# A change to a kernel

A Trainium2 kernel in raw Bass. Each change is traced through the code before it is run; then its result is given, and at the end why.

## The inputs

From the reference program:

~~~python
kernel_name = 'mk_flamingo_gated_d2_seqx_r8_6d8ba3'
~~~

The reference program's inputs, by name, type and shape:

~~~text
x: float32 [16, 128, 128]
ctx_1024: float32 [16, 77, 128]
g_xattn: float32 [2]
g_ffn: float32 [2]
L0_xattn_Wq: float32 [128, 128]
L0_xattn_bq: float32 [128]
L0_xattn_Wk: float32 [128, 128]
L0_xattn_bk: float32 [128]
L0_xattn_Wv: float32 [128, 128]
L0_xattn_bv: float32 [128]
L0_xattn_Wo: float32 [128, 128]
L0_xattn_bo: float32 [128]
L0_ffn_norm1_w: float32 [128]
L0_ffn_norm2_w: float32 [128]
L0_ffn_wq: float32 [128, 128]
L0_ffn_wk: float32 [128, 128]
L0_ffn_wv: float32 [128, 128]
L0_ffn_wo: float32 [128, 128]
L0_ffn_router_w: float32 [128, 8]
L0_ffn_sh_gate: float32 [128, 256]
L0_ffn_sh_up: float32 [128, 256]
L0_ffn_sh_down: float32 [256, 128]
L0_ffn_e_gate: float32 [8, 128, 256]
L0_ffn_e_up: float32 [8, 128, 256]
L0_ffn_e_down: float32 [8, 256, 128]
L1_xattn_w_sim: float32 [384]
L1_xattn_b_sim: float32 [1]
L1_xattn_W_qv: float32 [512, 128]
L1_xattn_b_qv: float32 [128]
L1_ffn_Wg: float32 [16, 128]
L1_ffn_We_gate: float32 [16, 64, 128]
L1_ffn_We_up: float32 [16, 64, 128]
L1_ffn_We_down: float32 [16, 128, 64]
L1_ffn_Ws_gate: float32 [256, 128]
L1_ffn_Ws_up: float32 [256, 128]
L1_ffn_Ws_down: float32 [128, 256]
L1_ffn_Wsg: float32 [1, 128]
~~~

## The kernel

This version passes the check below. Parts that the changes do not touch are left out, as marked.

~~~python
from contextlib import ExitStack
import concourse.bass as bass
from concourse import mybir
F32 = mybir.dt.float32
BF16 = mybir.dt.bfloat16
F32R = mybir.dt.float32r
I32 = mybir.dt.int32
U32 = mybir.dt.uint32
ALU = mybir.AluOpType
ACT = mybir.ActivationFunctionType
AX = mybir.AxisListType
P = 128
B = 16
D = 128
H = 16
DH = D // H
TC = 77
L = TC // H
NK = L * H
G = 4
GB = B // G
GT = GB * P
SCALE = float(DH) ** -0.5
LN_EPS = 1e-5
# ... lines 25 to 33 stand in the diff
PIECE = 32
LAG = 3
def build(nc, a, out):
    NC0 = E0 * F0 // P
    NC1 = E1 * F1 // P
    TURNS = [(0, 4), (4, 8), (8, 10)]
# ... lines 40 to 44 left out
    with ExitStack() as ctx:
# ... lines 46 to 49 left out
        PS = ctx.enter_context(nc.psum_tensor("PS", [P, 8, 512], F32))
        X = sb("X", [P, B, D])
        Z = sb("Z", [P, B, D])
        ctx_nat = sb("ctx_nat", [TC, B, D])
        ctx_t = sb("ctx_t", [P, B, TC])
        stats = sb("stats", [P, B, 6])
        mean, var, rstd, nmr, r2 = (sb(n, [P, B]) for n in ("mean", "var", "rstd", "nmr", "r2"))
        t_a, t_b, t_c = (sb(n, [P, B]) for n in ("t_a", "t_b", "t_c"))
        identf = sb("identf", [P, P])
        identb = sb("identb", [P, P], BF16)
        hmask = sb("hmask", [P, H])
# ... lines 61 to 64 left out
        bo_r = sb("bo_r", [P, D])
        bqv_r = sb("bqv_r", [P, D])
        tgb = sb("tgb", [P, D])
        bsim_c = sb("bsim_c", [P, 1])
        wqv = sb("wqv", [P, 4, D])
        wr0 = sb("wr0", [P, E0])
        wr1_nat = sb("wr1_nat", [E1 + 1, D])
# ... lines 72 to 75 left out
        XG = sb("XG", [P, GB, D])
        XGT = sb("XGT", [P, GT])
        HG1 = sb("HG1", [P, GB, D])
        work = [sb(f"work{k}", [P, GT]) for k in range(6)]
# ... lines 80 to 101 left out
        with ExitStack() as early:
            def sbe(name, shape, dt=F32):
                return early.enter_context(nc.sbuf_tensor(name, shape, dt))
            w_nat = sbe("w_nat", [P, 4, D])
            w_t = sbe("w_t", [P, 4, D])
            QA = work[0]
            KA4 = sbe("KA4", [P, GB, NK])
            VA4 = sbe("VA4", [P, GB, NK])
            V2 = work[1][:, 0:2 * D].rearrange("p (b d) -> p b d", b=2)
            mxA = sbe("mxA", [P, GB, H])
            PA = sbe("PA", [P, GB, L, H])
            PAT = work[2][:, 0:2 * P]
            wqkv = sbe("wqkv", [P, 3 * D])
            wo = sbe("wo", [P, D])
            XNB = [sbe(f"XNB{u}", [P, D]) for u in range(2)]
            XNT = [sbe(f"XNT{u}", [P, D]) for u in range(2)]
            T32 = sbe("T32", [P, 2, D])
            QS = [sbe(f"QS{u}", [P, H, SLOT], BF16) for u in range(2)]
            KS = [sbe(f"KS{u}", [P, H, SLOT], BF16) for u in range(2)]
            KT = [[sbe(f"KT{u}{v}", [P, H // 2, P], BF16) for v in range(2)] for u in range(2)]
# ... lines 122 to 132 stand in the diff
        W1H = [sb(f"W1H_{k}", [P, NC1 + 2, P], F32R) for k in KINDS]
        W1L = [sb(f"W1L_{k}", [P, NC1 + 2, P], F32R) for k in KINDS]
        WH, WL = [W0H, W1H], [W0L, W1L]
        BC, SG, HH = work[0:2], work[2:4], work[4:6]
        HHI = [sb(f"HHI{u}", [P, GT], F32R) for u in range(LAG)]
        HLO = [sb(f"HLO{u}", [P, GT], F32R) for u in range(LAG)]
# ... lines 139 to 148 left out
        def stage(name, **by):
            made = {}
            for eng, names in by.items():
                for n in names.split():
                    made[n] = sem(f"{name}_{n}")
                    at_one[eng].append(made[n])
            return made
        x_in, ctx_in, small_in, wa_in, wb_in, wr_in, wqv_in = (
            sem(n) for n in ("x_in", "ctx_in", "small_in", "wa_in", "wb_in", "wr_in", "wqv_in"))
        raw_in = [sem(f"raw_in{k}") for k in range(6)]
        halved = sem("halved")
        turn_ps, turn_hi, turn_lo = sem("turn_ps"), sem("turn_hi"), sem("turn_lo")
        consts, pool_c, dve_c = sem("consts"), sem("pool_c"), sem("dve_c")
        tg_ready, pre_ps, pre_sb = sem("tg_ready"), sem("pre_ps"), sem("pre_sb")
# ... lines 163 to 169 stand in the diff
        r_chain = [sem(f"r{m}_chain") for m in range(2)]
        m_sem = stage("m", pe="bc g u down yn", act="bc_sb silu hi yt", dve="hid lo yx x st", pool="scaled")
        c_sem = stage("c", pe="t s bt at bbt hq hc o", act="xt exp bexp at_sb hq_sb",
                      dve="xn e3 mx a bb bc hcr xh wb xu x", pool="cg xb")
        c_chain = sem("c_chain")
        ln_chain, m_ln = sem("ln_chain"), sem("m_ln")
# ... lines 176 to 181 left out
        def mixtures(eng, chunks, first_steps, matching):
# ... lines 183 to 187 left out
            with eng.Fori(0, G - 2) as i:
# ... lines 189 to 196 left out
        def is_last(g):
            return isinstance(g, int) and g == G - 1
# ... lines 199 to 203 left out
        def row(ap, n):
            return ap.rearrange("(a n) -> a n", a=1).broadcast_to([n, ap.shape[0]])
        def col(ap):
            return ap.rearrange("(n a) -> n a", a=1)
        @block.sync
        def _(sp):
            sp.dma_start(X[:], a["x"].rearrange("b s d -> s b d")).then_inc(x_in, 16)
            sp.dma_start(ctx_nat[:], a["ctx_1024"].rearrange("b s d -> s b d")).then_inc(ctx_in, 16)
            for i, n in enumerate(("Wq", "Wk", "Wv", "Wo")):
# ... lines 213 to 219 stand in the diff
                if k == 2:
                    sp.wait_ge(halved, 1)
                if n == "down":
                    sp.dma_start(r[:, 0:NC0, :], a["L0_ffn_e_down"].rearrange("e (c f) d -> f (e c) d", c=F0 // P)).then_inc(raw_in[k], 16)
                    sp.dma_start(r[:, NC0:NC0 + 2, :], a["L0_ffn_sh_down"].rearrange("(c f) d -> f c d", f=P)).then_inc(raw_in[k], 16)
                else:
                    sp.dma_start(r[:, 0:NC0, :].rearrange("d (e f) c -> d e (f c)", e=E0),
                                 a["L0_ffn_e_" + n].rearrange("e d f -> d e f")).then_inc(raw_in[k], 16)
                    sp.dma_start(r[:, NC0:NC0 + 2, :].rearrange("d a c -> d (a c)"), a["L0_ffn_sh_" + n]).then_inc(raw_in[k], 16)
            sp.dma_start(wr1_nat[0:E1, :], a["L1_ffn_Wg"]).then_inc(wr_in, 16)
            sp.dma_start(wr1_nat[E1:E1 + 1, :], a["L1_ffn_Wsg"]).then_inc(wr_in, 16)
            sp.dma_start(wqv[:], a["L1_xattn_W_qv"].rearrange("(k d) n -> d k n", d=D)).then_inc(wqv_in, 16)
            for k, n in enumerate(KINDS):
                r = raw[(k + 1) % 2]
                if k < 2:
                    sp.wait_ge(halved, k + 2)
                else:
                    sp.wait_ge(turn_ps, 3)
                if n == "down":
                    sp.dma_start(r[:, 0:NC1, :].rearrange("d c (a f) -> d (c a) f", a=2),
                                 a["L1_ffn_We_down"].rearrange("e d f -> d e f")).then_inc(raw_in[3 + k], 16)
                    sp.dma_start(r[:, NC1:NC1 + 2, :].rearrange("d a f -> d (a f)"), a["L1_ffn_Ws_down"]).then_inc(raw_in[3 + k], 16)
                else:
                    sp.dma_start(r[:, 0:NC1, :], a[f"L1_ffn_We_{n}"].rearrange("(c a) f d -> (a f) c d", a=2)).then_inc(raw_in[3 + k], 16)
                    sp.dma_start(r[:, NC1:NC1 + 2, :], a[f"L1_ffn_Ws_{n}"].rearrange("(c f) d -> f c d", f=P)).then_inc(raw_in[3 + k], 16)
            for g in range(G):
                sp.wait_ge(m_sem["x"], G + g + 2)
                sp.dma_start(out[g * GB:(g + 1) * GB].rearrange("b s d -> s b d"), X[:, g * GB:(g + 1) * GB, :]).then_inc(out_done, 16)
            sp.wait_ge(out_done, 16 * G)
        @block.gpsimd
        def _(pool):
            for s in at_one["pool"]:
                pool.sem_inc(s, 1)
            n = [0]
            def step(ins):
                n[0] += 1
                ins.then_inc(pool_c, 1)
                pool.wait_ge(pool_c, n[0])
            step(pool.memset(identf[:], 0.0))
            step(pool.affine_select(out=identf[:], in_=identf[:], compare_op=ALU.not_equal, fill=1.0, base=0,
                                    pattern=[[-1, P]], channel_multiplier=1))
            step(pool.tensor_copy(identb[:], identf[:]))
            step(pool.memset(hmask[:], 1.0))
            step(pool.affine_select(out=hmask[:], in_=hmask[:], compare_op=ALU.is_ge, fill=0.0, base=0,
# ... lines 264 to 270 stand in the diff
                step(pool.memset(KS[u][:].bitcast(F32), 0.0))
                pool.memset(KS[u][:, :, 48:50], 1.0)
                pool.memset(KT[u][0][:].bitcast(F32), 0.0)
                pool.memset(KT[u][1][:].bitcast(F32), 0.0)
            step(pool.memset(CS[:].bitcast(F32), 0.0))
# ... lines 276 to 279 left out
            step(pool.memset(sel1[:].bitcast(F32), 0.0))
            step(pool.tensor_copy(iota_e[:], iota_i[:]))
            for p in range(3):
                step(pool.affine_select(out=sel0[:], in_=sel0[:], compare_op=ALU.not_equal, fill=1.0,
                                        base=-PIECE * p, pattern=[[-1, E0], [0, P]], channel_multiplier=1))
                step(pool.affine_select(out=sel1[:, 0:NC1, :].rearrange("p c (a f) -> p c a f", a=2),
# ... lines 286 to 288 left out
                step(pool.affine_select(out=sel1[:, NC1, :], in_=sel1[:, NC1, :],
# ... lines 290 to 292 left out
            for k in range(3):
                pool.wait_ge(raw_in[k], 32)
                step(pool.tensor_copy(W0H[k][:], raw[k % 2][:]))
                pool.tensor_tensor(W0L[k][:], raw[k % 2][:], W0H[k][:].bitcast(F32), ALU.subtract).then_inc(halved, 1)
            with pool.Fori(0, B // 2) as i:
# ... lines 298 to 301 left out
            def low_tokens(m, g):
                pool.wait_ge(r_sem[m]["ht"], g * 2 + 3)
                at = bass.ds(g * GT, GT)
                pool.tensor_tensor(H2L[:, at], HT[m][side(m, g)][:], H2H[:, at].bitcast(F32), ALU.subtract).then_inc(r_sem[m]["low"], 1)
            for g in range(G):
                low_tokens(0, g)
            def chunks(m, g, inserts):
                n, per = NCH[m], MOE[m]["per"]
                base = g * n + OFF[m][0]
                for c in range(n):
                    if c < NSC[m]:
# ... lines 313 to 315 left out
                        pool.tensor_tensor(SG[c % 2][:], SG[c % 2][:], BC[e % 2][:], ALU.mult).then_inc(m_sem["scaled"], 1)
                    for f in inserts.get(c, ()):
                        f()
            def matching(g):
                def context(j):
                    pool.wait_ge(c_sem["hq"], g + 1)
                    pool.tensor_copy(CG[:, j:j + 2, :], ctx_nat[:, bass.ds(g * GB + j, 2), :]).then_inc(c_sem["cg"], 1)
                def bias(j):
                    pool.wait_ge(c_sem["xn"], g + 2)
                    Xg = X[:, bass.ds(g * GB + j, 2), :]
                    pool.tensor_tensor(Xg, Xg, tgb[:].unsqueeze(1).broadcast_to([P, 2, D]), ALU.add).then_inc(c_sem["xb"], 1)
# ... lines 327 to 330 left out
        def _(act):
            smalls = [(gates[:, 0:2], row(a["g_xattn"], P)), (gates[:, 2:4], row(a["g_ffn"], P)),
                      (bq_c[:], col(a["L0_xattn_bq"])), (bk_c[:], col(a["L0_xattn_bk"])), (bv_c[:], col(a["L0_xattn_bv"])),
                      (bo_r[:], row(a["L0_xattn_bo"], P)), (n1w[:], col(a["L0_ffn_norm1_w"])), (n2w[:], col(a["L0_ffn_norm2_w"])),
                      (w1_c[:], col(a["L1_xattn_w_sim"][0:D])), (w2s[:], col(a["L1_xattn_w_sim"][D:2 * D])),
                      (w3s[:], col(a["L1_xattn_w_sim"][2 * D:3 * D])), (bsim_c[:], row(a["L1_xattn_b_sim"], P)),
# ... lines 337 to 339 left out
            for s in at_one["act"]:
                act.sem_inc(s, 1)
# ... lines 342 to 344 left out
            act.activation(w_t[:].rearrange("p a b -> p (a b)"), PS[:, 0, :], ACT.Copy).then_inc(pre_sb, 1)
            for k in range(4):
                act.wait_ge(pre_ps, 2 + k)
                act.activation(ctx_t[:, 4 * k:4 * k + 4, :], PS[:, 1 + k, 0:4 * TC].rearrange("p (a b) -> p a b", a=4),
                               ACT.Copy).then_inc(pre_sb, 1)
            def attention_in(g):
                act.wait_ge(a_sem["t"], g + 2)
                act.wait_ge(a_sem["kv"], g + 1)
                act.activation(XGT[:], PS[:, 0, :], ACT.Copy).then_inc(a_sem["xt"], 1)
            def attention_out(g):
                act.wait_ge(a_sem["d"], g + 2)
                act.activation(PA[:], PA[:], ACT.Exp, scale=SCALE).then_inc(a_sem["e"], 1)
                act.wait_ge(a_sem["pt"], g + 2)
                act.wait_ge(a_sem["y"], g + 1)
                act.activation(PAT, PS[:, 5, 0:2 * P], ACT.Copy).then_inc(a_sem["pt_sb"], 1)
            attention_in(0)
            with act.Fori(0, G - 1) as g:
# ... lines 362 to 364 left out
            def slot(s, u0):
                def batch(k):
                    return s + k, (u0 + k) % 2
                def ok(k):
                    return not isinstance(s, int) or 0 <= s + k < B
# ... lines 370 to 378 stand in the diff
                if ok(3):
                    b, u = batch(3)
                    act.wait_ge(b_sem["t"], b + 2)
                    act.activation(XNT[u][:], PS[:, 4, 3 * D:4 * D], ACT.Copy, scale=n1w[:]).then_inc(b_sem["xt"], 1)
                if ok(0):
                    exp(0, 3)
                if ok(1):
                    b, u = batch(1)
                    act.wait_ge(b_sem["qm_t"], b + 2)
                    act.activation(QM[u][:].rearrange("p c s -> p (c s)"), PS[:, 5, :].bitcast(BF16), ACT.Copy).then_inc(b_sem["qm_sb"], 1)
                if ok(2):
# ... lines 390 to 399 stand in the diff
                    b, u = batch(3)
                    act.wait_ge(b_sem["t32"], b + 2)
                    if not (isinstance(b, int) and b < 2):
                        act.wait_ge(b_sem["qm_t"], b)
                    act.activation(QS[u][:, :, 0:24].rearrange("p h (c d) -> p h c d", c=3),
                                   T32[:, 0, :].rearrange("p (h d) -> p h d", h=H).unsqueeze(2).broadcast_to([P, H, 3, DH]),
                                   ACT.Copy).then_inc(b_sem["h"], 1)
                    act.activation(KS[u][:, :, 16:40].rearrange("p h (c d) -> p h c d", c=3),
# ... lines 408 to 419 stand in the diff
                if m == 1:
                    act.wait_ge(R["lg"], g + 1)
                    act.wait_ge(R["low"], g + 1)
                elif g >= 2:
                    act.wait_ge(R["lg"], g)
                    act.wait_ge(R["low"], g)
                scale = {"scale": n2w[:]} if m == 0 else {}
                act.activation(HT[m][side(m, g)][:], PS[:, RB[m][side(m, g)], :], ACT.Copy, **scale).then_inc(R["ht"], 1)
                act.activation(H2H[:, bass.ds(g * GT, GT)], PS[:, RB[m][side(m, g)], :], ACT.Copy, **scale).then_inc(R["ht"], 1)
# ... lines 429 to 433 left out
            act.activation(LG[:, :, 0:E0], LG[:, :, 0:E0], ACT.Exp).then_inc(R["e1"], 1)
            act.wait_ge(R["e2"], 2)
            act.activation(wsel[:, :, 1], wsel[:, :, 1], ACT.Exp).then_inc(R["e2"], 1)
            for k in range(2):
                act.wait_ge(R["ct"], k + 2)
                act.activation(CWT[:, k * 1024:(k + 1) * 1024], PS[:, 2 + k, :].bitcast(BF16), ACT.Copy).then_inc(R["ct_sb"], 1)
            S = m_sem
            def chunks(m, g, inserts):
                n, per = NCH[m], MOE[m]["per"]
                base = g * n + OFF[m][0]
                start = isinstance(g, int) and m == 0 and g == 0
                def leading(k):
# ... lines 446 to 448 left out
                    act.activation(HHI[turn_of(m, g, k)][:], HH[k % 2][:], ACT.Copy).then_inc(S["hi"], 1)
                for c in range(n):
                    if first_of_expert(m, c):
# ... lines 452 to 454 left out
                        act.activation(BC[e % 2][:], PS[:, 4, :], ACT.Copy).then_inc(S["bc_sb"], 1)
# ... lines 456 to 464 left out
            def out_t(m, g):
# ... lines 466 to 468 left out
                act.activation(YT[:], PS[:, 6, :], ACT.Copy).then_inc(S["yt"], 1)
            def turn(t):
                def go():
                    act.wait_ge(turn_ps, t + 1)
                    if t == 9:
                        act.activation(wr1[:], PS[:, TB[t % 2], 0:E1 + 1], ACT.Copy).then_inc(turn_hi, 1)
                    else:
                        c0, c1 = TURNS[t % 3]
                        act.activation(W1H[t // 3][:, c0:c1, :], PS[:, TB[t % 2], 0:(c1 - c0) * P].rearrange("p (c f) -> p c f", f=P),
                                       ACT.Copy).then_inc(turn_hi, 1)
                return go
            def matching(g):
                def xt():
                    act.wait_ge(c_sem["t"], g + 2)
                    act.wait_ge(c_sem["o"], g + 1)
                    act.activation(XGT[:], PS[:, 7, :], ACT.Copy).then_inc(c_sem["xt"], 1)
                def exps():
                    act.wait_ge(c_sem["mx"], g + 2)
                    for j in range(GB):
                        act.activation(AM[:, j, :], PS[:, 7, j * TC:(j + 1) * TC], ACT.Exp, bias=nmx[:, j:j + 1],
                                       accum_out=suma[:, j:j + 1]).then_inc(c_sem["exp"], 1)
                def bexp():
                    act.wait_ge(c_sem["bt"], g * 2 + 3)
                    act.activation(BB[0:GB, :], PS[0:GB, 5, 0:P], ACT.Exp, bias=bm[:], accum_out=bs[:, 0:1]).then_inc(c_sem["bexp"], 1)
                def at_sb():
                    act.wait_ge(c_sem["at"], g + 2)
                    act.activation(AMT, PS[0:TC, 7, :], ACT.Copy).then_inc(c_sem["at_sb"], 1)
                def hq_sb():
                    act.wait_ge(c_sem["hq"], g + 2)
                    act.activation(HQ, PS[:, 7, :], ACT.Copy).then_inc(c_sem["hq_sb"], 1)
                def rexp():
                    act.wait_ge(r_sem[1]["e1"], g * 2 + 2)
                    act.activation(LG[:, 0:GB, :], LG[:, 0:GB, :], ACT.Exp).then_inc(r_sem[1]["e1"], 1)
                def ct_sb():
                    act.wait_ge(r_sem[1]["ct"], g + 2)
                    act.activation(CWT[:, bass.ds(g * GT, GT)], PS[:, 5, 0:GT // 2].bitcast(BF16), ACT.Copy).then_inc(r_sem[1]["ct_sb"], 1)
# ... lines 505 to 511 left out
            act.activation(HHI[(every - 1) % LAG][:], HH[1][:], ACT.Copy).then_inc(S["hi"], 1)
            out_t(1, G)
        @block.vector
        def _(dve):
# ... lines 516 to 553 left out
            for s in at_one["dve"]:
                dve.sem_inc(s, 1)
# ... lines 556 to 567 left out
            def norm(g):
# ... lines 569 to 584 left out
            def values_out(g):
                dve.wait_ge(a_sem["v2"], g + 2)
                dve.wait_ge(a_sem["y"], g + 1)
                dve.tensor_tensor(V2, PS[:, 3, 0:2 * D].rearrange("p (b d) -> p b d", b=2),
                                  bo_r[:].unsqueeze(1).broadcast_to([P, 2, D]), ALU.add).then_inc(a_sem["v2_sb"], 1)
            def less_row_maximum(g):
# ... lines 591 to 593 left out
                A(dve.tensor_reduce(mxA[:], S4.rearrange("p (b l h) -> p b h l", b=GB, h=H), AX.X, ALU.max))
                dve.wait_ge(a_sem["pt"], g + 1)
                dve.tensor_tensor(PA[:], S4.rearrange("p (b l h) -> p b l h", b=GB, h=H),
                                  mxA[:].unsqueeze(2).broadcast_to([P, GB, L, H]), ALU.subtract).then_inc(a_sem["d"], 1)
            def probabilities(g):
                dve.wait_ge(a_sem["e"], g + 2)
                A(dve.tensor_reduce(mxA[:], PA[:].rearrange("p b l h -> p b h l"), AX.X, ALU.add))
                A(dve.reciprocal(mxA[:], mxA[:]))
                dve.tensor_tensor(PA[:], PA[:], mxA[:].unsqueeze(2).broadcast_to([P, GB, L, H]), ALU.mult).then_inc(a_sem["p"], 1)
            def attended(g):
                dve.wait_ge(a_sem["y"], g + 2)
                Xg = X[:, bass.ds(g * GB, GB), :]
                for u in range(2):
                    Xu = Xg.rearrange("p (k u) d -> p k u d", u=2)[:, :, u, :]
                    ins = dve.scalar_tensor_tensor(out=Xu, in0=PS[:, 6 + u, 0:2 * D].rearrange("p (b d) -> p b d", b=2),
                                                   scalar=tg[:, 0:1], in1=Xu, op0=ALU.mult, op1=ALU.add)
# ... lines 610 to 614 left out
            norm(0)
            queries_keys_values(0)
            values_out(0)
            with dve.Fori(0, G - 1) as g:
                norm(g + 1)
# ... lines 620 to 630 left out
            lnc(dve.tensor_tensor(t_a[:], rstd[:], rstd[:], ALU.mult))
            lnc(dve.tensor_tensor(t_c[:], t_a[:], var[:], ALU.mult))
            rsqrt(r2[:], t_c[:], RMS_EPS)
            PER = 6
            Bc = Chain(b_chain, PER)
            def slot(s, u0):
                def batch(k):
                    return s + k, (u0 + k) % 2
                def ok(k):
                    return not isinstance(s, int) or 0 <= s + k < B
                def rowmax(k, j):
                    b, u = batch(k)
# ... lines 643 to 645 left out
                if ok(1):
# ... lines 647 to 649 left out
                    b, u = batch(1)
                    dve.wait_ge(b_sem["max"], b * 4 + 5)
                    dve.wait_ge(b_sem["q_t"], b + 2)
# ... lines 653 to 655 left out
                if ok(2):
                    b, u = batch(2)
                    Bc.begin(b)
                    dve.wait_ge(b_sem["h"], b * 2 + 3)
                    q, k = T32[:, 0, :].rearrange("p (h d) -> p h d", h=H), T32[:, 1, :].rearrange("p (h d) -> p h d", h=H)
                    Bc(dve.tensor_tensor(q, q, QS[u][:, :, 0:8], ALU.subtract), 1)
                    Bc(dve.tensor_tensor(k, k, KS[u][:, :, 16:24], ALU.subtract), 1)
                    Bc(dve.tensor_copy(QS[u][:, :, 32:48].rearrange("p h (c d) -> p h c d", c=2),
                                       q.unsqueeze(2).broadcast_to([P, H, 2, DH])), 1)
                    Bc(dve.tensor_copy(KS[u][:].rearrange("p h (c d) -> p h c d", c=2)[:, :, :, 8:16],
                                       k.unsqueeze(2).broadcast_to([P, H, 2, DH])), 1)
                    Bc(dve.memset(QS[u][:, :, 48:50], 0.0), 1)
                    Bc(dve.tensor_tensor(QS[u][:, :, 24:32], q, QS[u][:, :, 32:40], ALU.subtract), 1)
                    dve.tensor_tensor(KS[u][:, :, 0:8], k, KS[u][:, :, 8:16], ALU.subtract).then_inc(b_sem["split"], 1)
                    Bc.end()
                if ok(3):
                    b, u = batch(3)
                    dve.wait_ge(b_sem["qkv"], b + 2)
                    if not (isinstance(b, int) and b == 0):
# ... lines 675 to 682 stand in the diff
                    dve.wait_ge(b_sem["k_t"], b + 2)
                    src = PS[:, 6, :].bitcast(BF16)
                    dve.tensor_copy(KT[u][0][0:64].rearrange("p c s -> p (c s)"), src[0:64, :])
# ... lines 686 to 697 stand in the diff
                        dve.wait_ge(b_sem["t"], b)
                        dve.wait_ge(b_sem["z0"], b)
                    normalise(XNB[u][:], b).then_inc(b_sem["xn"], 1)
                if ok(2):
                    rowmax(2, 0)
                if ok(0):
                    b, u = batch(0)
                    dve.wait_ge(b_sem["wo"], b + 2)
                    dve.wait_ge(b_sem["z0"], b + 2)
                    dve.tensor_tensor(Z[:, b, :], PS[:, 7, 360:488], Z[:, b, :], ALU.add).then_inc(b_sem["z"], 1)
# ... lines 708 to 719 stand in the diff
            lnc(dve.tensor_tensor(t_c[:], t_c[:], var[:], ALU.add))
            rsqrt(r2[:], t_c[:], RMS_EPS)
            def less_maximum(m, C, nb):
                R, E = r_sem[m], (E0, E1)[m]
                EW = E + m
                LGb, LGm, tb = LG[:, 0:nb, 0:EW], LG[:, 0:nb, 0:E], first(t_b, nb)
                wide = tb.unsqueeze(2).broadcast_to([P, nb, E])
                C(dve.tensor_copy(LGb, PS[:, LB[m], 0:nb * EW].rearrange("p (b e) -> p b e", b=nb)))
                C(dve.tensor_reduce(tb, LGm, AX.X, ALU.max))
                if m == 1:
                    C(dve.tensor_scalar(LG[:, 0:nb, E1:E1 + 1], LG[:, 0:nb, E1:E1 + 1], -1.0, None, ALU.mult))
                dve.tensor_tensor(LGm, LGm, wide, ALU.subtract).then_inc(R["e1"], 1)
            def two_largest(m, g, C, nb):
                R, E = r_sem[m], (E0, E1)[m]
                EW = E + m
                LGm, PRm, tb = LG[:, 0:nb, 0:E], PR[:, 0:nb, 0:E], first(t_b, nb)
                wide = tb.unsqueeze(2).broadcast_to([P, nb, E])
                dve.wait_ge(R["e1"], g * 2 + 3)
                C(dve.tensor_reduce(tb, LGm, AX.X, ALU.add))
                C(dve.reciprocal(tb, tb))
                C(dve.tensor_tensor(PRm, LGm, wide, ALU.mult))
# ... lines 741 to 749 left out
            def weights_of_two(m, g, C, nb):
                R, E = r_sem[m], (E0, E1)[m]
                tb = first(t_b, nb)
                w0, w1, p0, p1 = wsel[:, 0:nb, 0], wsel[:, 0:nb, 1], top[:, 0:nb, 0], top[:, 0:nb, 1]
                if m == 0:
# ... lines 755 to 757 left out
                    C(dve.reciprocal(w0, tb))
                    C(dve.tensor_tensor(w1, w1, w0, ALU.mult))
                else:
                    C(dve.tensor_tensor(tb, p0, p1, ALU.add))
                    C(dve.reciprocal(tb, tb))
                    C(dve.tensor_tensor(w0, p0, tb, ALU.mult))
                    C(dve.tensor_tensor(w1, p1, tb, ALU.mult))
                dve.wait_ge(consts, 2)
                io = iota_e[:, 0:E].unsqueeze(1).broadcast_to([P, nb, E])
                cm, ct = comb[:, 0:nb, 0:E], combt[:, 0:nb, 0:E]
                C(dve.tensor_tensor(cm, io, topf[:, 0:nb, 0:1].broadcast_to([P, nb, E]), ALU.is_equal))
                C(dve.tensor_tensor(cm, cm, wsel[:, 0:nb, 0:1].broadcast_to([P, nb, E]), ALU.mult))
                C(dve.tensor_tensor(ct, io, topf[:, 0:nb, 1:2].broadcast_to([P, nb, E]), ALU.is_equal))
                C(dve.tensor_tensor(ct, ct, wsel[:, 0:nb, 1:2].broadcast_to([P, nb, E]), ALU.mult))
                C(dve.tensor_tensor(cm, cm, ct, ALU.add))
            def in_pieces(m, g, C, nb):
                R, E = r_sem[m], (E0, E1)[m]
                EW = E + m
                if m == 1:
                    sg = comb[:, 0:nb, E1:E1 + 1]
                    C(dve.tensor_scalar(sg, LG[:, 0:nb, E1:E1 + 1], 1.0, None, ALU.add))
                    C(dve.reciprocal(sg, sg))
                dve.wait_ge(R["ct"], g + 1)
# ... lines 781 to 791 left out
            for g in range(G):
                if g >= 2:
                    dve.wait_ge(R["t"], g)
                for j in range(GB):
                    b = g * GB + j
                    ins = dve.tensor_scalar(HG[0][g % 2][:, j, :], Z[:, b, :], r2[:, bass.ds(b, 1)], None, ALU.mult)
# ... lines 798 to 806 left out
            def chunks(m, g, inserts):
# ... lines 808 to 816 left out
                for c in range(n):
# ... lines 818 to 824 left out
                    dve.tensor_tensor(HH[c % 2][:], PS[:, 2 + c % 2, :], SG[c % 2][:], ALU.mult).then_inc(S["hid"], 1)
# ... lines 826 to 831 left out
            def ffn_input(g):
                Xg = X[:, g * GB:(g + 1) * GB, :]
                dve.scalar_tensor_tensor(out=Xg, in0=Z[:, g * GB:(g + 1) * GB, :], scalar=tg[:, 2:3], in1=Xg,
                                         op0=ALU.mult, op1=ALU.add).then_inc(S["yx"], 1)
            def residual(m, g):
# ... lines 837 to 840 left out
                at = (g - 1) * GB if not (m == 1 and of_first) else (G - 1) * GB
                Xg = X[:, bass.ds(at, GB), :]
                dve.scalar_tensor_tensor(out=Xg, in0=PS[:, 7, :].rearrange("p (b d) -> p b d", b=GB),
                                         scalar=tg[:, 2:3] if of_first else tg[:, 3:4], in1=Xg,
                                         op0=ALU.mult, op1=ALU.add).then_inc(S["x"], 1)
                if of_first:
# ... lines 847 to 850 left out
                    ins.then_inc(S["st"], 1)
# ... lines 852 to 861 left out
            def matching(g):
# ... lines 863 to 867 left out
                def norm_a(i=g):
                    dve.wait_ge(S["st"], 1 + (min(i + 1, G) if isinstance(i, int) else i + 1))
# ... lines 870 to 878 left out
                def e3():
                    dve.wait_ge(c_sem["xt"], g + 2)
                    dve.wait_ge(c_sem["s"], g + 1)
                    dve.wait_ge(c_sem["o"], g + 1)
                    dve.tensor_scalar(E3T[:], XGT[:], w3s[:], w2s[:], ALU.mult, ALU.add).then_inc(c_sem["e3"], 1)
# ... lines 884 to 893 left out
                def soft():
                    dve.wait_ge(c_sem["exp"], g * GB + GB + 1)
                    CC(dve.reciprocal(rca[:], suma[:]))
                    dve.tensor_tensor(AM, AM, rca[:].unsqueeze(2).broadcast_to([P, GB, TC]), ALU.mult).then_inc(c_sem["a"], 1)
                    dve.wait_ge(c_sem["bexp"], g + 2)
                    CC(dve.reciprocal(bs[:, 1:2], bs[:, 0:1]))
                    dve.tensor_scalar(BB[0:GB, :], BB[0:GB, :], bs[:, 1:2], None, ALU.mult).then_inc(c_sem["bb"], 1)
# ... lines 901 to 904 left out
                def product():
                    dve.wait_ge(c_sem["hq_sb"], g + 2)
                    dve.tensor_tensor(XH[:], PS[:, 7, :], XGT[:], ALU.mult).then_inc(c_sem["xh"], 1)
                def weights():
# ... lines 909 to 911 left out
                    for j in range(GB):
                        ins = dve.scalar_tensor_tensor(out=WB[:, j, :], in0=wqv[:, 3, :], scalar=HC[:, j:j + 1], in1=wqv[:, 0, :],
                                                       op0=ALU.mult, op1=ALU.add)
                    ins.then_inc(c_sem["wb"], 1)
                def update():
                    dve.wait_ge(c_sem["o"], g + 2)
                    dve.wait_ge(c_sem["xb"], g * 2 + 3)
                    Xg = X[:, bass.ds(g * GB, GB), :]
                    dve.scalar_tensor_tensor(out=Xg, in0=PS[:, 5, :].rearrange("p (b d) -> p b d", b=GB), scalar=tg[:, 1:2],
                                             in1=Xg, op0=ALU.mult, op1=ALU.add).then_inc(c_sem["xu"], 1)
# ... lines 922 to 945 left out
            dve.wait_ge(S["down"], every - LAG + 1)
            t = (every - 1) % LAG
            dve.tensor_tensor(HLO[t][:], HH[1][:], HHI[t][:].bitcast(F32), ALU.subtract).then_inc(S["lo"], 1)
            residual(1, G)
        @block.tensor
# ... lines 951 to 956 stand in the diff
                ins = pe.transpose(PS[:, 0, i * D:(i + 1) * D], w_nat[:, i, :], identf[:])
            ins.then_inc(pre_ps, 1)
            pe.wait_ge(ctx_in, 16)
            for k in range(4):
                for j in range(4):
                    ins = pe.transpose(PS[:, 1 + k, j * TC:(j + 1) * TC], ctx_nat[:, 4 * k + j, :], identf[0:TC, 0:TC])
                ins.then_inc(pre_ps, 1)
            pe.wait_ge(pre_sb, 5)
            def turn_and_project(g):
                pe.wait_ge(a_sem["xn"], g + 2)
                pe.wait_ge(a_sem["xt"], g + 1)
                for j in range(GB):
                    ins = pe.transpose(PS[:, 0, j * P:(j + 1) * P], XG[:, j, :], identf[:])
                ins.then_inc(a_sem["t"], 1)
                pe.wait_ge(a_sem["xt"], g + 2)
                pe.wait_ge(a_sem["qkv_sb"], g + 1)
                pe.matmul(PS[:, 1, :], w_t[:, 0, :], XGT[:], start=True, stop=True)
                keys = ctx_t[:, bass.ds(g * GB, GB), 0:NK]
                pe.matmul(PS[:, 2, 0:GB * NK], w_t[:, 1, :], keys, start=True, stop=True)
                pe.matmul(PS[:, 2, GB * NK:2 * GB * NK], w_t[:, 2, :], keys, start=True, stop=True).then_inc(a_sem["kv"], 1)
            def project_values(g):
                pe.wait_ge(a_sem["qkv_sb"], g + 2)
                pe.wait_ge(a_sem["v2_sb"], g + 1)
                for j in range(2):
                    ins = pe.matmul(PS[:, 3, j * D:(j + 1) * D], VA4[:, 2 * j:2 * j + 2, :].rearrange("p b k -> p (b k)"), w_t[:, 3, :],
# ... lines 982 to 989 left out
            def turn_probabilities(g):
                pe.wait_ge(a_sem["p"], g + 2)
                pe.wait_ge(a_sem["pt_sb"], g + 1)
                for j in range(2):
                    ins = pe.transpose(PS[:, 5, j * P:(j + 1) * P], PA[:, 2 * j:2 * j + 2, :, :].rearrange("p b l h -> p (b l h)"),
                                       identf[:])
                ins.then_inc(a_sem["pt"], 1)
            def attend(g):
# ... lines 998 to 1000 left out
                for j in range(GB):
                    k, r = j // 2, slice(NK * (j % 2), NK * (j % 2 + 1))
                    ins = pe.matmul(PS[:, 6 + j % 2, k * D:(k + 1) * D], PAT[r, k * P:(k + 1) * P], V2[r, k, :], start=True, stop=True)
# ... lines 1004 to 1006 left out
            with pe.Fori(0, G - 1) as g:
                strided_scores(g)
                turn_and_project(g + 1)
                turn_probabilities(g)
                attend(g)
                project_values(g + 1)
            strided_scores(G - 1)
# ... lines 1014 to 1020 stand in the diff
                def ok(k):
                    return not isinstance(s, int) or 0 <= s + k < B
                def scores(k, j):
                    b, u = batch(k)
                    if j == 0:
                        pe.wait_ge(b_sem["k_sb"], b + 2)
                        pe.wait_ge(b_sem["q_sb"], b + 2)
                    if not (isinstance(b, int) and 4 * b + j < 2):
# ... lines 1029 to 1033 left out
                def scores_t(k, j):
                    b, u = batch(k)
                    if j == 0:
                        pe.wait_ge(b_sem["qm_sb"], b + 2)
                    if not (isinstance(b, int) and 4 * b + j < 2):
                        pe.wait_ge(b_sem["exp"], b * 4 + (j - 1) + 1)
                    for h in range(4 * j, 4 * j + 4):
# ... lines 1041 to 1055 stand in the diff
                                           source[:, 2 * c:2 * c + 2, :].rearrange("p h d -> p (h d)"), identb[:])
                    ins.then_inc(signal, 1)
                if ok(1):
# ... lines 1059 to 1065 stand in the diff
                    if not (isinstance(b, int) and b == 0):
                        pe.wait_ge(b_sem["xt"], b + 1)
                        pe.wait_ge(b_sem["v"], b + 1)
                    pe.transpose(PS[:, 4, 3 * D:4 * D], XNB[u][:], identf[:]).then_inc(b_sem["t"], 1)
                if ok(1):
# ... lines 1071 to 1077 stand in the diff
                    pe.matmul(PS[:, 4, 0:3 * D], XNT[u][:], wqkv[:], start=True, stop=True).then_inc(b_sem["qkv"], 1)
                if ok(0):
                    scores_t(0, 3)
                if ok(1):
                    b, u = batch(1)
# ... lines 1083 to 1090 stand in the diff
                    if not (isinstance(b, int) and b == 0):
                        pe.wait_ge(b_sem["k_sb"], b + 1)
                    turn(KS[u], 6, b_sem["k_t"])
                    if not (isinstance(b, int) and b == 0):
# ... lines 1095 to 1121 stand in the diff
                for j in range(GB):
                    ins = pe.matmul(PS[:, LB[m], bass.ds((at + j) * EW, EW)], HT[m][side(m, g)][:, j * P:(j + 1) * P], w[:], start=True, stop=True)
                ins.then_inc(R["lg"], 1)
            def turn_tokens(m, g):
                R = r_sem[m]
                pe.wait_ge(R["h"], g + 2)
# ... lines 1128 to 1131 left out
                for j in range(GB):
                    ins = pe.transpose(PS[:, RB[m][side(m, g)], j * P:(j + 1) * P], HG[m][side(m, g)][:, j, :], identf[:])
# ... lines 1134 to 1142 left out
            for b in range(B):
                ins = pe.transpose(PS[:, 2 + b // 8, :].bitcast(BF16)[:, (b % 8) * P:(b % 8 + 1) * P], CS[:, b, :], identb[:])
                if b % 8 == 7:
                    ins.then_inc(r_sem[0]["ct"], 1)
            pe.wait_ge(r_sem[0]["ct_sb"], 3)
# ... lines 1148 to 1161 left out
            def turn_out(q):
                pe.wait_ge(S["yt"], q + 1)
                pe.wait_ge(S["x"], q)
                if not isinstance(q, int):
# ... lines 1166 to 1168 left out
                if isinstance(q, int) and q == 5:
                    pe.wait_ge(c_sem["exp"], G * GB + 1)
                for j in range(GB):
                    ins = pe.transpose(PS[:, 7, j * P:(j + 1) * P], YT[:, j * P:(j + 1) * P], identf[:])
                ins.then_inc(S["yn"], 1)
            def chunks(m, g, inserts):
                n, per = NCH[m], MOE[m]["per"]
                base = g * n + OFF[m][0]
                start = isinstance(g, int) and m == 0 and g == 0
                q = g + m * G
                xh, xl = H2H[:, bass.ds(g * GT, GT)], H2L[:, bass.ds(g * GT, GT)]
                before = 0 if m == 1 and isinstance(g, int) and g == 0 else m
                if m == 1:
                    pe.wait_ge(r_sem[1]["low"], g + 2)
                    pe.wait_ge(r_sem[1]["ct_sb"], g + 2)
                for c in range(n):
                    if first_of_expert(m, c):
                        e = c // per
                        pe.wait_ge(S["bc_sb"], g * NBC[m] + OFF[m][2] + e + 1)
                        pe.matmul(PS[:, 4, :], SEL[m][:, e, :], CWT[:, bass.ds(g * GT, GT)], start=True, stop=True).then_inc(S["bc"], 1)
# ... lines 1189 to 1202 left out
            def turn(t):
                def go():
                    bank = TB[t % 2]
                    if t == 9:
                        pe.wait_ge(turn_lo, 8)
                        pe.transpose(PS[:, bank, 0:E1 + 1], wr1_nat[:], identf[0:E1 + 1, 0:E1 + 1]).then_inc(turn_ps, 1)
# ... lines 1209 to 1220 left out
            def matching(g):
# ... lines 1222 to 1226 left out
                def sims():
                    pe.wait_ge(c_sem["e3"], g + 2)
                    pe.wait_ge(c_sem["xt"], g + 2)
# ... lines 1230 to 1233 left out
                def bts():
                    pe.wait_ge(c_sem["mx"], g + 2)
                    pe.transpose(PS[0:GB, 5, 0:P], bt[:], identf[:]).then_inc(c_sem["bt"], 1)
                def ats():
# ... lines 1238 to 1242 left out
                    ins.then_inc(c_sem["at"], 1)
                def bbts():
                    pe.wait_ge(c_sem["bb"], g + 2)
                    pe.transpose(PS[:, 5, P:2 * P], BB[:], identf[:]).then_inc(c_sem["bbt"], 1)
# ... lines 1247 to 1252 left out
                def hcs():
                    pe.wait_ge(c_sem["bc"], g + 2)
                    pe.wait_ge(r_sem[1]["ct_sb"], g + 1)
# ... lines 1256 to 1267 left out
                def ct():
# ... lines 1269 to 1273 left out
                    ins.then_inc(r_sem[1]["ct"], 1)
# ... lines 1275 to 1303 left out
~~~

## The check

Each version is built for the chip and then run in the instruction-level simulator with its race detector on. The run must end, and the outputs must be finite and agree with the reference within bounds. A version can fail by a data race, a semaphore race, a deadlock, NaN or inf, wrong values, a read of memory that it has not written, or a refusal by the build. The simulator fills memory that was never written with NaN and refuses most reads of bytes that still belong to an earlier tile. The race detector takes semaphore waits and drains, with what follows from them, as order. Queue order serves between TensorE's matmuls and transposes, except in the row-tile case below; on another engine it does not order a compute instruction's write after an earlier compute instruction's read, whatever the distance. It also counts as data races, when nothing orders them, two engines on one PSUM bank and 32-partition quadrant, reads included; two matmuls from different row tiles of one tiling mode into one bank and quadrant; and two Pool instructions in which different Q7 cores both read or both write the same 16 partitions, the cores being counted from each operand's start partition. A wait on an engine's compute instruction covers its earlier compute instructions. Most reads of SBUF or PSUM bytes last written under another tensor's name are refused, padding included.

## Change 1, to the kernel above

~~~diff
--- before.py
+++ after.py
@@ -25,9 +25,10 @@
 RMS_EPS = 1e-6
 RSQRT_SEED = float(0x5F3759DF)
 SLOT = 64
-VW = 9
-PV_N = 96
-VA_W = VW * (H - 1) + PV_N
+RING = 4
+COL = 32
+HB = 4
+VZ_W = HB * (P + DH)
 E0, F0 = 8, 256
 E1, F1 = 16, 64
 KINDS = ("gate", "up", "down")
@@ -122,11 +123,11 @@
             QT = sbe("QT", [P, H // 2, P], BF16)
             QM = [sbe(f"QM{u}", [P, H // 2, P], BF16) for u in range(2)]
             nmax = sbe("nmax", [P, H])
-            EX = work[3:5]
-            VA = sbe("VA", [P, B, VA_W])[:]
-            rden = sbe("rden", [P, H])
-            CN = sbe("CN", [P, H, DH])
-            CT = sbe("CT", [P, D])
+            EX = [sbe(f"EX{j}", [P, HB * P]) for j in range(HB)]
+            VZ = [sbe(f"VZ{v}", [P, VZ_W]) for v in range(RING)]
+            ones = sbe("ones", [P, HB, COL])
+            RDT = sbe("RDT", [P, P])
+            CT = sbe("CT", [P, P])
         H2H = sb("H2H", [P, B * P], F32R)
         H2L = sb("H2L", [P, B * P], F32R)
         CWT = sb("CWT", [P, B * P], BF16)
@@ -163,7 +164,7 @@
         out_done = sem("out_done")
         a_sem = stage("a", pe="t kv v2 s pt y", act="xt e pt_sb", dve="xn qkv_sb v2_sb d p x")
         a_chain = sem("a_chain")
-        b_sem = stage("b", pe="t qkv k_t q_t s qm_t st pv ct wo", act="xt h q_sb qm_sb exp ct_sb",
+        b_sem = stage("b", pe="t qkv k_t q_t s qm_t st pv wo", act="xt h q_sb qm_sb exp",
                       dve="xn t32 v split k_sb max m norm z zs", pool="z0")
         b_chain = sem("b_chain")
         r_sem = [stage(f"r{m}", pe="t lg ct", act="ht ct_sb", dve="h e1 e2 cs", pool="low") for m in range(2)]
@@ -213,7 +214,10 @@
                 sp.dma_start(w_nat[:, i, :], a["L0_xattn_" + n]).then_inc(wa_in, 16)
             for i, n in enumerate(("wq", "wk", "wv")):
                 sp.dma_start(wqkv[:, i * D:(i + 1) * D], a["L0_ffn_" + n]).then_inc(wb_in, 16)
-            sp.dma_start(wo[:], a["L0_ffn_wo"]).then_inc(wb_in, 16)
+            for j in range(HB):
+                for c in range(HB):
+                    at, head = COL * j + DH * c, HB * c + j
+                    sp.dma_start(wo[at:at + DH, :], a["L0_ffn_wo"][DH * head:DH * head + DH, :]).then_inc(wb_in, 16)
             sp.dma_start(wr0[:], a["L0_ffn_router_w"]).then_inc(wr_in, 16)
             for k, n in enumerate(KINDS):
                 r = raw[k % 2]
@@ -264,7 +268,11 @@
                                     pattern=[[-DH, H]], channel_multiplier=1))
             step(pool.affine_select(out=hmask[:], in_=hmask[:], compare_op=ALU.is_ge, fill=0.0, base=DH - 1,
                                     pattern=[[DH, H]], channel_multiplier=-1))
-            pool.memset(VA, 1.0)
+            for v in range(RING):
+                pool.memset(VZ[v][:], 0.0)
+            step(pool.memset(ones[:], 0.0))
+            for c in range(HB):
+                pool.memset(ones[:, c, DH * c:DH * c + DH], 1.0)
             pool.memset(BB[:], 0.0)
             for u in range(2):
                 pool.memset(QS[u][:].bitcast(F32), 0.0)
@@ -370,9 +378,9 @@
                 def exp(k, j):
                     b, u = batch(k)
                     act.wait_ge(b_sem["st"], b * 4 + (j + 1) + 1)
-                    if not (isinstance(b, int) and 4 * b + j < 2):
-                        act.wait_ge(b_sem["pv"], b * 4 + (j - 1) + 1)
-                    act.activation(EX[j % 2][:], PS[:, 2 + j % 2, :], ACT.Exp, scale=SCALE).then_inc(b_sem["exp"], 1)
+                    if not (isinstance(b, int) and b == 0):
+                        act.wait_ge(b_sem["pv"], HB + (b - 1) * 4 + j + 1)
+                    act.activation(EX[j][:], PS[:, 2 + j % 2, :], ACT.Exp, scale=SCALE).then_inc(b_sem["exp"], 1)
                 if ok(0):
                     exp(0, 1)
                     exp(0, 2)
@@ -390,10 +398,6 @@
                     b, u = batch(2)
                     act.wait_ge(b_sem["q_t"], b + 2)
                     act.activation(QT[:].rearrange("p c s -> p (c s)"), PS[:, 5, :].bitcast(BF16), ACT.Copy).then_inc(b_sem["q_sb"], 1)
-                if ok(0):
-                    b, u = batch(0)
-                    act.wait_ge(b_sem["ct"], b + 2)
-                    act.activation(CT[:], PS[:, 7, 232:360], ACT.Copy).then_inc(b_sem["ct_sb"], 1)
                 if ok(1):
                     exp(1, 0)
                 if ok(3):
@@ -408,12 +412,12 @@
                                    T32[:, 1, :].rearrange("p (h d) -> p h d", h=H).unsqueeze(2).broadcast_to([P, H, 3, DH]),
                                    ACT.Copy).then_inc(b_sem["h"], 1)
             for s in range(-4, 0):
-                slot(s, s % 2)
-            with act.Fori(0, (B - 4) // 2) as i:
-                for u in range(2):
-                    slot(i * 2 + u, u)
+                slot(s, s % RING)
+            with act.Fori(0, (B - 4) // RING) as i:
+                for u in range(RING):
+                    slot(i * RING + u, u)
             for s in range(B - 4, B):
-                slot(s, s % 2)
+                slot(s, s % RING)
             def turned_tokens(m, g):
                 R = r_sem[m]
                 act.wait_ge(R["t"], g + 2)
@@ -675,8 +679,11 @@
                         dve.wait_ge(b_sem["split"], b + 1)
                     dve.tensor_scalar(T32[:], PS[:, 4, 0:2 * D].rearrange("p (a d) -> p a d", a=2), r2[:, bass.ds(b, 1)], None,
                                       ALU.mult).then_inc(b_sem["t32"], 1)
-                    dve.tensor_scalar(VA[:, b, 0:VW * H].rearrange("p (h d) -> p h d", h=H)[:, :, 0:DH],
-                                      PS[:, 4, 2 * D:3 * D].rearrange("p (h d) -> p h d", h=H), r2[:, bass.ds(b, 1)], None,
+                    if not (isinstance(b, int) and b < RING):
+                        dve.wait_ge(b_sem["pv"], HB + (b - RING) * 4 + 4)
+                    blocks = VZ[(u0 + 3) % RING][:].rearrange("p (c x) -> p c x", c=HB)[:, :, 0:P]
+                    dve.tensor_scalar(blocks.rearrange("p c (j y) -> p c j y", j=HB)[:, :, :, 0:DH],
+                                      PS[:, 4, 2 * D:3 * D].rearrange("p (c j d) -> p c j d", c=HB, j=HB), r2[:, bass.ds(b, 1)], None,
                                       ALU.mult).then_inc(b_sem["v"], 1)
                 if ok(2):
                     b, u = batch(2)
@@ -686,12 +693,12 @@
                     dve.tensor_copy(KT[u][1][64:128].rearrange("p c s -> p (c s)"), src[64:128, :]).then_inc(b_sem["k_sb"], 1)
                 if ok(0):
                     b, u = batch(0)
-                    O = PS[:, 7, 0:VW * H].rearrange("p (h d) -> p h d", h=H)
-                    dve.wait_ge(b_sem["pv"], b * 4 + 5)
-                    dve.reciprocal(rden[:], O[:, :, DH]).then_inc(b_sem["norm"], 1)
+                    dve.wait_ge(b_sem["pv"], HB + b * 4 + 4)
+                    dve.reciprocal(RDT[:], PS[:, 7, P:2 * P]).then_inc(b_sem["norm"], 1)
                     dve.wait_ge(b_sem["norm"], b * 2 + 2)
-                    dve.tensor_tensor(CN[:], O[:, :, 0:DH], rden[:].unsqueeze(2).broadcast_to([P, H, DH]),
-                                      ALU.mult).then_inc(b_sem["norm"], 1)
+                    if not (isinstance(b, int) and b == 0):
+                        dve.wait_ge(b_sem["wo"], b + 1)
+                    dve.tensor_tensor(CT[:], PS[:, 7, 0:P], RDT[:], ALU.mult).then_inc(b_sem["norm"], 1)
                 if ok(4):
                     b, u = batch(4)
                     if not (isinstance(b, int) and b < 2):
@@ -708,12 +715,12 @@
                     dve.wait_ge(b_sem["z"], b + 2)
                     dve.bn_stats(stats[:, b, :], Z[:, b, :]).then_inc(b_sem["zs"], 1)
             for s in range(-4, 0):
-                slot(s, s % 2)
-            with dve.Fori(0, (B - 4) // 2) as i:
-                for u in range(2):
-                    slot(i * 2 + u, u)
+                slot(s, s % RING)
+            with dve.Fori(0, (B - 4) // RING) as i:
+                for u in range(RING):
+                    slot(i * RING + u, u)
             for s in range(B - 4, B):
-                slot(s, s % 2)
+                slot(s, s % RING)
             dve.wait_ge(b_sem["zs"], B + 1)
             moments()
             lnc(dve.tensor_tensor(t_c[:], mean[:], mean[:], ALU.mult))
@@ -951,6 +958,7 @@
         def _(pe):
             for s in at_one["pe"]:
                 pe.sem_inc(s, 1)
+            pe.sem_inc(b_sem["pv"], HB - 1)
             pe.wait_ge(consts, 1)
             pe.wait_ge(wa_in, 16 * 4)
             for i in range(4):
@@ -1014,7 +1022,7 @@
             turn_probabilities(G - 1)
             attend(G - 1)
             pe.wait_ge(a_sem["x"], G + 1)
-            pe.wait_ge(wb_in, 16 * 4)
+            pe.wait_ge(wb_in, 16 * (3 + HB * HB))
             def slot(s, u0):
                 def batch(k):
                     return s + k, (u0 + k) % 2
@@ -1041,15 +1049,20 @@
                         ins = pe.matmul(PS[:, 2 + j % 2, (h % 4) * P:(h % 4 + 1) * P], KT[u][h % 2][:, h // 2, :], QM[u][:, h // 2, :],
                                         start=True, stop=True)
                     ins.then_inc(b_sem["st"], 1)
-                def values(j):
+                def values():
                     b, u = batch(0)
-                    pe.wait_ge(b_sem["exp"], b * 4 + (j + 1) + 1)
-                    if j == 0 and not (isinstance(b, int) and b == 0):
-                        pe.wait_ge(b_sem["z"], b + 1)
-                    for h in range(4 * j, 4 * j + 4):
-                        ins = pe.matmul(PS[:, 7, VW * h:VW * h + PV_N], EX[j % 2][:, (h % 4) * P:(h % 4 + 1) * P],
-                                        VA[:, b, VW * h:VW * h + PV_N], start=True, stop=True)
-                    ins.then_inc(b_sem["pv"], 1)
+                    if not (isinstance(b, int) and b == 0):
+                        pe.wait_ge(b_sem["norm"], b * 2 + 1)
+                    for j in range(HB):
+                        pe.wait_ge(b_sem["exp"], b * 4 + (j + 1) + 1)
+                        for i in range(HB):
+                            pe.matmul(PS[COL * i:COL * i + COL, 7, 0:P], VZ[u0 % RING][:, P * j + COL * i:P * j + COL * i + COL],
+                                      EX[j][:, i * P:(i + 1) * P], start=(j == 0), stop=(j == HB - 1))
+                    for j in range(HB):
+                        for i in range(HB):
+                            ins = pe.matmul(PS[COL * i:COL * i + COL, 7, P:2 * P], ones[:, j, :],
+                                            EX[j][:, i * P:(i + 1) * P], start=(j == 0), stop=(j == HB - 1))
+                        ins.then_inc(b_sem["pv"], 1)
                 def turn(source, bank, signal):
                     for c in range(H // 2):
                         ins = pe.transpose(PS[:, bank, :].bitcast(BF16)[:, c * P:(c + 1) * P],
@@ -1059,7 +1072,6 @@
                     scores(1, 2)
                 if ok(0):
                     scores_t(0, 1)
-                    values(0)
                 if ok(3):
                     b, u = batch(3)
                     pe.wait_ge(b_sem["xn"], b + 2)
@@ -1071,7 +1083,6 @@
                     scores(1, 3)
                 if ok(0):
                     scores_t(0, 2)
-                    values(1)
                 if ok(3):
                     b, u = batch(3)
                     pe.wait_ge(b_sem["xt"], b + 2)
@@ -1083,8 +1094,6 @@
                     pe.wait_ge(b_sem["m"], b * 2 + 3)
                     pe.wait_ge(b_sem["q_sb"], b + 2)
                     turn(QS[u], 5, b_sem["qm_t"])
-                if ok(0):
-                    values(2)
                 if ok(2):
                     b, u = batch(2)
                     pe.wait_ge(b_sem["split"], b + 2)
@@ -1095,27 +1104,23 @@
                         pe.wait_ge(b_sem["qm_sb"], b + 1)
                     turn(QS[u], 5, b_sem["q_t"])
                 if ok(0):
-                    values(3)
+                    values()
                 if ok(2):
                     scores(2, 0)
                     scores(2, 1)
-                if ok(0):
-                    b, u = batch(0)
-                    pe.wait_ge(b_sem["norm"], b * 2 + 3)
-                    pe.transpose(PS[:, 7, 232:360], CN[:].rearrange("p h d -> p (h d)"), identf[:]).then_inc(b_sem["ct"], 1)
                 if ok(1):
                     scores_t(1, 0)
                 if ok(0):
                     b, u = batch(0)
-                    pe.wait_ge(b_sem["ct_sb"], b + 2)
+                    pe.wait_ge(b_sem["norm"], b * 2 + 3)
                     pe.matmul(PS[:, 7, 360:488], CT[:], wo[:], start=True, stop=True).then_inc(b_sem["wo"], 1)
             for s in range(-4, 0):
-                slot(s, s % 2)
-            with pe.Fori(0, (B - 4) // 2) as i:
-                for u in range(2):
-                    slot(i * 2 + u, u)
+                slot(s, s % RING)
+            with pe.Fori(0, (B - 4) // RING) as i:
+                for u in range(RING):
+                    slot(i * RING + u, u)
             for s in range(B - 4, B):
-                slot(s, s % 2)
+                slot(s, s % RING)
             def logits(m, g, at):
                 R, EW, w = r_sem[m], (E0, E1 + 1)[m], (wr0, wr1)[m]
                 pe.wait_ge(R["ht"], g * 2 + 3)
~~~

### Trace

1. Hunks in order:
 - Constants: `RING = 4`, `COL = 32`, `HB = 4`, `VZ_W = 4*(128+8) = 544`.
 - Buffers: `EX` leaves `work[3:5]` for four own tiles; `VZ` ring of four, `ones`, `RDT`, `CT` replace `VA`, `rden`, `CN`.
 - Semaphores: `ct` and `ct_sb` go.
 - SP: `wo` loaded in 16 row blocks on `wb_in`.
 - Pool: memsets of `VZ` and `ones`.
 - ACT: `exp` waits on `pv` of the previous batch and writes `EX[j]`; the `CT` copy goes; loops step by 4.
 - DVE: V goes into `VZ`; reciprocal and product come from bank 7 columns 128:256 and 0:128 into `RDT` and `CT`.
 - PE: `pv` gets 3 more at the start; `values()` becomes one column-tiled block; the wait on `z` becomes one on `norm`; the transpose of `CN` goes.

2. Does the block layout compute the right heads? DVE writes head 4c+j at offset 136c+32j, 8 wide. The matmul for (j, i) takes columns 128j+32i to +32, so head 4j+i sits at 8j inside the window. The left neighbour ends at 8j-16 ≤ 8 relative to the window start, which for j=3 needs care: 136·3+32(i-1)+8 minus (384+32i) is 24-32+8 = 0. So "8j-16" was the wrong expression; the end is 8j-24, which is 0 for j=3, just outside. The right neighbour starts at 8j+32. The highest column is 512 of 544. Head 4j+i lands on partitions 32i+8j, and `at, head = COL * j + DH * c, HB * c + j` puts the `wo` rows there. `ones[:, c, DH * c:DH * c + DH]` gives denominators on the same partitions. The values agree.

3. Accumulation bits: per quadrant i, `start=(j == 0)` opens the value group, and all its four matmuls finish issuing before the denominator group starts. The second `first_mm` clears bits of the bank and quadrant but not data, as the Trainium skill's PSUM page states, and the value group is then complete. All matmuls use the full 128 rows, so no two row tiles meet. Output starts 0/32/64/96 are legal column tiles.

4. Space: new tiles take 8192+8704+512+512+512 = 18432 bytes against 14784+64+512+512 = 15872. The early stack comes to about 53568 bytes. The printed tensors that follow it (`H2H` through `HLO`) come to 63488, so the early part does not set the peak.

5. First writes: `step(pool.memset(ones[:], 0.0))` is awaited before the 1.0 slices. PE passes `consts` before anything, and DVE's first `VZ` write follows `qkv` from PE. The `wo` count is 3+16 transfers, matching `16 * (3 + HB * HB)`.

6. `pv` values: initial 1+3 = 4. After batch b, 4+4(b+1). `exp` of (b, j) waits 4+4(b-1)+j+1, which is the denominator matmul j of batch b-1, the last reader of `EX[j]`. In the loop at i=0, b=0 asks at most 4, already met. `VZ` slot reuse for b=3 in the loop asks 4+(-1)·4+4 = 4, met; for b=4 it asks 8, all of batch 0. DVE's reciprocal asks 8 for b=0, right.

7. Deadlock? In slot s, `values()` needs exp(s,3), which needs `scores_t(0, 3)` issued earlier on PE. exp(s+1,0) needs `pv` of slot s and `scores_t(1, 0)`, both issued after things that do not need it. DVE's k_sb precedes `norm`, and `k_t` precedes `values()`. No cycle appears.

8. `RDT` rewrite after the earlier read on DVE: reciprocal(b) waits on `pv`(b), and PE issued that after `wait_ge(b_sem["norm"], b * 2 + 1)`, so the earlier product is finished. `CT` rewrite waits `wo` ≥ b+1. Both are ordered.

9. The removed wait `pe.wait_ge(b_sem["z"], b + 1)`: DVE's `Z[:, b, :]` addition reads `PS[:, 7, 360:488]`, and the next `values()` writes `PS[.., 7, 0:P]`, the same bank and quadrants. The new wait, norm ≥ 2b+1, is met by product(b-1), which precedes z(b-1) on DVE. Does another wait cover z(b-1)?
 - Middle slot s=5: before `values()`, PE waits `split` ≥ (s+2)+2 = 9. DVE does split(7) in slot 5, after z(4) at the end of slot 4. Covered.
 - s=13: split(15) exists, covered.
 - s=14: `ok(2)` fails since 16 is outside B. PE still waits `m` ≥ 15·2+3 = 33 under `ok(1)`. The matching DVE `ok(1)` block lies in slot 14 after z(13); its increment line is left out, but the place is fixed by the waits on `max` and `q_t`. Covered.
 - s=15: `ok(1)`, `ok(2)`, `ok(3)` all fail. PE runs `scores_t(0,1..3)` and `values()`, waiting only for `exp`, and `norm` ≥ 31.

10. Follow slot 15. norm = 1+2·15 = 31 is reached by product(14). PE issues wo(14) at the end of slot 14. DVE's z(14) waits `wo` ≥ 16 and then reads bank 7. PE meanwhile goes on to scores of batch 15 and `values()`. ACT's exp(15, j) waits only `st` and `pv`, both from PE, so `exp` carries no word of z(14). Nothing orders z(14) before the first matmul of `values()` for b=15. The PSUM page of the Trainium skill treats any TensorE write and VectorE read at the same time in one bank and quadrant as a collision, whatever the columns.

11. The wo(b) write into bank 7 against DVE reads is ordered by norm ≥ 2b+3, and z(15) has no later writer within this loop. No other removed wait (`ct`, `ct_sb`) leaves a gap, since `CT` now comes from DVE under `norm`.

12. Ranking: the only fault is the unordered pair z(14) and values(15) on bank 7. It holds on the printed lines whatever the timing, because no chain of waits joins them. The race detector should report it as a PSUM bank conflict, a data race, before outputs matter.

Verdict before the run: it fails with a data race (chance of passing: 8 in 100).

### Result

The version failed with a data race.

~~~text
PsumBankConflict: PSUM bank conflict (core 0): PE WRITE(PS) and the earlier DVE READ(PS) both use PSUM bank 7, partitions 0-31, and nothing orders them: the earlier instruction is DVE instruction #490 and engine PE is only synchronized with DVE instructions through #489.
Prior Instruction I-2950 : DVE TensorTensor wait:S[b_z0]>=16 out=[dt.float32@Z_set+1792:[[2048, 128], [1, 128]]] in=[dt.float32@PS_set+3944:[[4096, 128], [1, 128]], dt.float32@Z_set+1792:[[2048, 128], [1, 128]]] op=AluOpType.add  update:S[b_z]++1
Current Instruction I-5708 :  PE Matmult wait:S[b_exp]>=62 out=[dt.float32@PS_set+3584:[[4096, 32], [1, 128]]] in=[dt.float32@EX0_set:[[512, 128], [1, 128]], dt.float32@VZ3_set:[[544, 128], [1, 32]]] start_tensor_calc=True stop_tensor_calc=False tile_size=(128, 32) tile_position=(0, 0) 
~~~

## Trying a fix

Steps 9 and 10 found this. Offset 3944 is bank 7 column 360, `S[b_z0]>=16` and `Z_set+1792` make DVE #490 z(14), and `S[b_exp]>=62` with `VZ3_set` is the first value matmul of batch 15. The repair restores z ≥ b+1 in `values()`.

~~~diff
--- before.py
+++ after.py
@@ -1054,4 +1054,5 @@
                     if not (isinstance(b, int) and b == 0):
                         pe.wait_ge(b_sem["norm"], b * 2 + 1)
+                        pe.wait_ge(b_sem["z"], b + 1)
                     for j in range(HB):
                         pe.wait_ge(b_sem["exp"], b * 4 + (j + 1) + 1)
~~~

With z starting at 1, z(14) brings it to 16, which batch 15 now awaits before its first value matmul. In the loop, batch 0 asks 1 and passes. No cycle arises: z(b-1) needs wo(b-1), issued one slot earlier, and the same wait stood in the passing kernel. The counts of `pv` and the `VZ` ring recount correctly. What remains is a fault hidden behind this one in left-out lines or in the shifted early buffers. Chance of passing: 90 in 100.

The patched version passed the check.

The patched version passed, so the added `z` wait closes the reported pair, though it was not run on a chip. It is a cure. The `norm` wait kept above it is redundant: on DVE the product of batch b-1 comes before its `z` addition. Given up is any overlap of that addition with the value matmuls of batch 15.

## Why change 1 failed

The deciding rule is that a PSUM bank is guarded per 32-partition quadrant: two engines in one bank and quadrant need an order even at disjoint columns. It stands in the check's terms and in the Trainium skill's page on PSUM. Before the change, `pe.wait_ge(b_sem["z"], b + 1)` gave that order in `values(0)`. On a chip an overlap would raise `PSUM_COLLISION` and corrupt data by that page; how often these two would overlap in time was not measured.

The trace in hindsight. Steps 9 and 10 decided it, and they hold: they went through the substitutes for the removed `z` wait slot by slot and found none in slot 15. The recounts agree: 31 for `norm`, 33 for `m` at s=14, 9 for `split` at s=5, 8 for the first reciprocal, and 53568 and 63488 bytes. Step 2 corrected its own expression to 8j-24.

Step 5 leaned on the unprinted increment of `consts`, and step 9 on the unprinted `m` increment, as it said. The patched version, which differs by one added wait, settles the doubts on head layout, accumulation, space and deadlock for the simulator.

To carry over. When a wait is swapped for one met by an earlier instruction of the same engine, list what still orders the later accesses that the old wait guarded, here those to a PSUM bank, and trace the final slots of the pipeline, where conditional blocks and their waits drop out.
